# A change to a kernel

A Trainium2 kernel in raw Bass. Each change is traced through the code before it is run; then its result is given, and at the end why.

## The inputs

The reference program's inputs, by name, type and shape:

~~~text
x: float32 [3125, 64]
src: int32 [100000]
dst: int32 [100000]
edge_attr_16: float32 [100000, 16]
edge_attr_32: float32 [100000, 32]
edge_type_3: int32 [100000]
node_type_2: int32 [3125]
L0_gnn_W1: float32 [2, 64, 64]
L0_gnn_b1: float32 [2, 64]
L0_gnn_W2: float32 [2, 64, 64]
L0_gnn_b2: float32 [2, 64]
L0_gnn_W3: float32 [2, 64, 64]
L0_gnn_b3: float32 [2, 64]
L0_gnn_W4: float32 [2, 64, 64]
L0_gnn_b4: float32 [2, 64]
L0_gnn_W5: float32 [3, 16, 64]
L0_gnn_b5: float32 [3, 64]
L1_gnn_We: float32 [32, 64]
L1_gnn_be: float32 [64]
L1_gnn_Wm: float32 [64, 64]
L1_gnn_bm: float32 [64]
~~~

## The kernel

This version passes the check below. Parts that the changes do not touch are left out, as marked.

~~~python
import concourse.bass as bass
from concourse import mybir
from contextlib import ExitStack
N_NODES = 3125
N_EDGES = 100000
C = 64
F0, F1 = 16, 32
T_EDGE = 3
P = 128
NP = 125
NT = N_NODES // NP
CH = 512
TILES = CH // P
CHUNKS = 2 * -(-N_EDGES // (4 * CH))
HALF = CHUNKS * CH
EP = 2 * HALF
ROW = 256
ROWS = EP // ROW
PER_P = EP // P
CUT_ROW = 2 * (HALF - 1)
DUMP = EP
# ... lines 22 to 28 stand in the diff
ZEROS = 28
ZEROS_EARLY = 10
WHOLE = NP // 16 * 16
# ... lines 32 to 34 left out
SPLIT = 2
KT = (NT + SPLIT - 1) // SPLIT
KHALF = (KT + 1) // 2
PE_J = TILES - 1
PE_EDGES = 2 * P
PAIR_EDGES = 2 * PE_EDGES
RING1 = 4
SLOTS = 4
# ... lines 43 to 46 left out
PICK_SLOTS = 4
PICKS = len(range(0, CHUNKS, 2))
def gnn_program(nc, t, out):
    f32, bf16, f16, i32 = mybir.dt.float32, mybir.dt.bfloat16, mybir.dt.float16, mybir.dt.int32
    ALU, ACT, AX = mybir.AluOpType, mybir.ActivationFunctionType, mybir.AxisListType
    ctx = ExitStack()
    with ctx:
        def sb(name, shape, dt=f32):
            return ctx.enter_context(nc.sbuf_tensor(name, shape, dt))
# ... lines 56 to 59 left out
        def sems(name):
            return [sem(f"{name}_{s}") for s in range(2)]
        def scratch(name, shape, dt=f32):
            return nc.dram_tensor(name, shape, dt).ap()
        d_keep = scratch("d_keep", [1, EP], bf16)
        d_pen = scratch("d_pen", [1, EP], bf16)
        d_type = scratch("d_type", [1, EP], bf16)
        d_slot = scratch("d_slot", [CHUNKS, PE_EDGES], f16)
        d_part = scratch("d_part", [CHUNKS, PE_EDGES], f16)
        d_pick = scratch("d_pick", [CHUNKS, PE_EDGES], f16)
# ... lines 70 to 84 stand in the diff
        slot_of = sb("slot_of", [P, KT])
        pick_of = sb("pick_of", [NP, NT])
        sel = sb("sel", [P, 2, 3 * C])
# ... lines 88 to 90 left out
        wm = sb("wm", [C + 1, C])
        late_all = sb("late", [NP, KT * PAIR_EDGES // 2])
        late = late_all[:, 0:NT * 2 * C].rearrange("p (i q c) -> p i q c", q=2, c=C)
        xT = late[0:C + 1, :, :, :].rearrange("p i q c -> p (i q c)")[:, 0:N_NODES]
        typed = [sb(f"typed{k}", [P, 2, NT, C]) for k in range(2)]
# ... lines 96 to 104 left out
        row_i = sb("row_i", [P, NT], i32)
        block1 = sb("block1", [P, NT * ROW])
        found_all = block1[:, :].bitcast(i32).rearrange("p (i k) -> p i k", i=NT)
        found = found_all[0:NP, :, :]
        ntype_all = sb("ntype_i", [NP, N_NODES], i32)
# ... lines 110 to 114 left out
        end = sb("end", [NP, NT])
        start = sb("start", [NP, NT])
# ... lines 117 to 122 stand in the diff
        mid = sb("mid", [NP, 2])
        mid_same = sb("mid_same", [NP, 1])
        cross = sb("cross", [NP, NT])
        not_cross = sb("not_cross", [NP, NT])
        fix = sb("fix", [16, C])
        mb_col = sb("mb_col", [NP, 1])
        lane_i = sb("lane_i", [C, 1], i32)
        lane = sb("lane", [C, 1])
        mb_i = sb("mb_i", [C, 1], i32)
# ... lines 132 to 146 left out
        feat = [sb(f"feat{s}", [P, CH]) for s in range(2)]
        featm = [sb(f"featm{s}", [P, CH]) for s in range(2)]
# ... lines 149 to 152 left out
        prod = [sb(f"prod{s}", [P, CH]) for s in range(2)]
# ... lines 154 to 160 left out
        before, y, down, mexp = h3d, q2_sb, msg, run
# ... lines 162 to 183 left out
        both_parts = typed[0][0:NP, :, :, :].rearrange("p a i c -> p (a i c)").bitcast(bf16)
        table0 = [part.rearrange("p (i c) -> p i c", c=2 * C)
                  for part in (both_parts[:, 0:NT * 2 * C], both_parts[:, NT * 2 * C:2 * NT * 2 * C], ntype_all[:, :].bitcast(bf16)[:, 0:NT * 2 * C])]
        left0 = typed[1][0:NP, :, :, :].rearrange("p a i c -> p (a i c)").rearrange("p (i c) -> p i c", c=2 * C)
        feat1 = feat + featm
        relu = relu + [prod[0][:, :]]
        own = [b[:, :, :].rearrange("p j c -> p (j c)") for b in inj]
# ... lines 191 to 197 stand in the diff
        var = sb("var", [NP, NT])
        std = sb("std", [NP, NT])
        rstd = sb("rstd", [NP, NT])
# ... lines 201 to 207 stand in the diff
        p_pick = [wide[1][:, s * CH:s * CH + PE_EDGES] for s in range(2)]
        p_inj, p_num, p_prob, p_out0 = bank
        p_m, p_decay, p_out1 = bank[0:3], bank[3], wide[0]
        p_hot = [wide[1][:, s * CH:(s + 1) * CH] for s in range(2)]
        s_const, s_nodes, s_edges = sem("s_const"), sem("s_nodes"), sem("s_edges")
        s_wzero, s_weights, s_ones = sem("s_wzero"), sem("s_weights"), sem("s_ones")
# ... lines 214 to 216 left out
        s_h24, s_h3, s_rowlists, s_lists = sem("s_h24"), sem("s_h3"), sem("s_rowlists"), sem("s_lists")
        s_row_i, s_end, s_shift = sem("s_row_i"), sem("s_end"), sem("s_shift")
        s_first_i, s_last_i, s_injzero, s_inj = sem("s_first_i"), sem("s_last_i"), sem("s_injzero"), sem("s_inj")
        s_fix, s_fixed, s_mbcol, s_mbps, s_mb_i = sem("s_fix"), sem("s_fixed"), sem("s_mbcol"), sem("s_mbps"), sem("s_mb_i")
# ... lines 221 to 231 left out
        s_cut, s_square, s_squared, s_var, s_sqrt, s_x1, s_x1_out = (sem("s_cut"), sem("s_square"), sem("s_squared"),
                                                                      sem("s_var"), sem("s_sqrt"), sem("s_x1"), sem("s_x1_out"))
        s_got = [sem(f"s_got_{g}") for g in range(GROUPS)]
# ... lines 235 to 245 left out
        s_mb, s_maxwide, s_maxps, s_dmx, s_wgt = (sem("s_mb"), sem("s_maxwide"),
                                                                  sem("s_maxps"), sem("s_dmx"), sem("s_wgt"))
        s_feats, s_fT, s_fTsb, s_y = sem("s_feats"), sem("s_fT"), sem("s_fTsb"), sem("s_y")
# ... lines 249 to 254 stand in the diff
            return 16 * 2 * tiles_of(b) * len(range(b, CHUNKS, RING))
        pairs0 = [len(range(s, PICKS, 2)) for s in range(2)]
        slots0 = [16 * len(range(b, PICKS, PICK_SLOTS)) for b in range(SLOTS)]
        def wait(eng, semaphore, count):
            if count > 0:
                eng.wait_ge(semaphore, count)
        @block.sync
        def _(sp):
            sp.dma_start(keys[:, :], t["keys"].to_broadcast([NP, ROWS])).then_inc(s_keys, 16)
            sp.dma_start(xT[0:C], t["xT"]).then_inc(s_nodes, 16)
            sp.dma_start(ntype_i[:, :], t["node_type"].to_broadcast([C + 1, N_NODES])).then_inc(s_nodes, 16)
# ... lines 266 to 270 left out
            sp.dma_start(ident[:, :], t["ident"]).then_inc(s_const, 16)
# ... lines 272 to 281 left out
            sp.dma_start(wm[0:C, :], t["Wm"]).then_inc(s_weights, 16)
            sp.dma_start(wm[C:C + 1, :], t["bm"]).then_inc(s_weights, 16)
            flat = d_inj[0:EP, :].rearrange("(z p r) c -> z p (r c)", z=ZEROS, p=P)
            sp.wait_ge(s_zeros, 1)
            sp.wait_ge(s_nodes, 16 * 8)
            for z in range(ZEROS_EARLY):
                sp.dma_start(flat[z], zeros[:, :]).then_inc(s_injzero, 16)
# ... lines 289 to 294 stand in the diff
                sp.dma_start(of_node[a:b], H[a:b, :, C:3 * C]).then_inc(s_h24, 16)
            def load_features0(s, r, of_edge):
                wait(sp, masked[s], r)
                for h in range(2):
                    sp.dma_start(types[s][h * C:(h + 1) * C, :],
                                 d_type[:, bass.ds(of_edge[h], CH)].to_broadcast([C, CH])).then_inc(feat_in[s], 16)
                    sp.dma_start(feat[s][h * C:h * C + T_EDGE * F0, :],
                                 t["ea16x3T"][:, bass.ds(of_edge[h], CH)]).then_inc(feat_in[s], 16)
            def load_keep(s, r, of_edge):
                wait(sp, keep_copied[s], r)
                wait(sp, h3_ready[s], r)
                for h in range(2):
                    sp.dma_start(keep[s][h * C:(h + 1) * C, :],
                                 d_keep[:, bass.ds(of_edge[h], CH)].to_broadcast([C, CH])).then_inc(keep_in[s], 16)
            def load_inj(s, r, of_inj):
                wait(sp, injT[s], r)
                sp.dma_start(inj[s][:, :, :], d_inj[bass.ds(of_inj, 2 * CH), :]
# ... lines 312 to 319 stand in the diff
            sp.wait_ge(s_h24, 32)
            for z in range(ZEROS_EARLY, ZEROS):
                sp.dma_start(flat[z], zeros[:, :]).then_inc(s_injzero, 16)
            def load_pick(u):
                if u >= PICK_SLOTS:
                    sp.wait_ge(hot_ready[u % 2], 2 * ((u - PICK_SLOTS) // 2 + 1))
                sp.dma_start(pick_slots[u % PICK_SLOTS], d_pick[2 * u:2 * u + 1, :].to_broadcast([P, PE_EDGES])).then_inc(slots_in[u % PICK_SLOTS], 16)
# ... lines 327 to 330 left out
            sp.wait_ge(s_fix, 16)
# ... lines 332 to 343 left out
            def load_slots(u):
                if u >= SLOTS:
                    sp.wait_ge(hot_ready[u % 2], 2 * (pairs0[u % 2] + (u - SLOTS) // 2 + 1))
                sp.dma_start(slots[u % SLOTS], d_slot[2 * u:2 * u + 2, :].rearrange("(o a) e -> o (a e)", o=1)
                             .to_broadcast([P, PAIR_EDGES])).then_inc(slots_in[u % SLOTS], 16)
            def load_parts(u):
                sp.wait_ge(own_ready[u % 2], pairs0[u % 2] + u // 2)
                sp.dma_start(parts[u % 2], d_part[2 * u:2 * u + 2, :].rearrange("(o a) e -> o (a e)", o=1)
                             .to_broadcast([P, PAIR_EDGES])).then_inc(parts_in[u % 2], 16)
# ... lines 353 to 360 left out
            sp.dma_start(cut0[:, :], d_run0[CUT_ROW:CUT_ROW + 1, :].to_broadcast([NP, C])).then_inc(s_cut, 16)
            def load_features1(c):
                if c >= FEATS1:
                    sp.wait_ge(z_ready[c % 2], (c - FEATS1) // 2 + 1)
                for h in range(2):
# ... lines 366 to 372 stand in the diff
                                 d_pen[:, bass.ds(of_edge[h], CH)].to_broadcast([C, CH])).then_inc(keep_in[s], 16)
            sp.wait_ge(s_ones1, 1)
            for c in range(FEATS1):
                load_features1(c)
            for c in range(2):
# ... lines 378 to 385 stand in the diff
                if c % 2 == 0 and c // 2 + 2 < PAIRS:
                    load_parts(c // 2 + 2)
# ... lines 388 to 391 left out
            for s in range(2):
                sp.wait_ge(stored[s], 16 * 2 * EACH)
# ... lines 394 to 401 stand in the diff
            pool.iota(node_i[:, :], pattern=[[1, NT]], base=0, channel_multiplier=NT).then_inc(s_iota, 1)
            pool.iota(lane_i[:, :], pattern=[[0, 1]], base=0, channel_multiplier=HALF).then_inc(s_iota, 1)
            pool.iota(slot_i[:, :], pattern=[[1, KT]], base=0, channel_multiplier=KT).then_inc(s_iota, 1)
# ... lines 405 to 417 stand in the diff
                if c == 2:
                    pool.wait_ge(s_end, 1)
                if c >= RING:
                    pool.wait_ge(q2_ready[c % 2], (c - RING) // 2 + 1)
                for h in range(2):
                    for j in range(tiles_of(c)):
                        at = h * TILES + j
                        pool.indirect_dma_start(out=ring[c % RING][:, j, h, :], out_offset=None, in_=d_h24,
                                                in_offset=bass.IndirectOffsetOnAxis(ap=idx[:, c, at:at + 1], axis=0)).then_inc(got_rows[c % RING], 16)
            def gather1(c):
                if c >= RING1:
                    pool.wait_ge(z_ready[c % 2], (c - RING1) // 2 + 1)
                for h in range(2):
                    for j in range(PE_J):
                        at = h * TILES + j
                        pool.indirect_dma_start(out=rows1[c % RING1][:, j, h, :], out_offset=None, in_=d_x1,
                                                in_offset=bass.IndirectOffsetOnAxis(ap=idx[:, c, at:at + 1], axis=0)).then_inc(got_rows[c % RING1], 16)
# ... lines 435 to 438 left out
            pool.indirect_dma_start(out=fix[:, :], out_offset=None, in_=d_h3,
                                    in_offset=bass.IndirectOffsetOnAxis(ap=mid_i[0:16, 1:2], axis=0)).then_inc(s_fix, 16)
            pool.wait_ge(s_injzero, 16 * ZEROS)
            pool.wait_ge(s_first_i, 1)
            for i in range(NT):
                pool.indirect_dma_start(out=d_inj, out_offset=bass.IndirectOffsetOnAxis(ap=first_i[:, i:i + 1], axis=0),
                                        in_=H_all[:, i, 3 * C:4 * C], in_offset=None).then_inc(s_inj, 16)
# ... lines 446 to 456 stand in the diff
            pool.wait_ge(s_mb_i, 1)
            for s in range(2):
                pool.wait_ge(max_out[s], 32 * (CHUNKS // 2))
            for q, of_edge in ((1, d_before), (2, d_own)):
                pool.indirect_dma_start(out=max_ab[:, q:q + 1], out_offset=None, in_=of_edge,
# ... lines 462 to 470 stand in the diff
                act.dma_start(w_nodes[0:C, :, a:b], t["W" + name].rearrange("t f h -> f t h")).then_inc(s_nodes, 16)
                act.dma_start(w_nodes[C:C + 1, :, a:b], t["b" + name].rearrange("(a t) h -> a t h", a=1)).then_inc(s_nodes, 16)
            act.dma_start(mid_i[:, :], t["mid"].to_broadcast([NP, 2])).then_inc(s_keys, 16)
# ... lines 474 to 476 left out
            for n, i in enumerate(range(NT_DVE, NT)):
# ... lines 478 to 481 left out
            for i in range(NT):
                act.wait_ge(s_proj, i + 1)
                act.activation(H[:, i, :], bank[i % 4][0:NP, 0:4 * C], ACT.Copy).then_inc(s_sel, 1)
# ... lines 485 to 487 left out
            act.activation(slot_rows, bank[3][0:CHUNKS, 0:2 * PE_EDGES], ACT.Copy).then_inc(s_slot_rows, 1)
            act.activation(pick_rows, bank[1][0:CHUNKS, 0:PE_EDGES], ACT.Copy).then_inc(s_slot_rows, 1)
# ... lines 490 to 495 left out
            act.activation(table0[0], H[:, :, C:3 * C], ACT.Copy).then_inc(s_rounded, 1)
# ... lines 497 to 506 left out
            def copy_keep(s, r, c):
                act.wait_ge(keep_in[s], 32 * (r + 1))
                wait(act, run_ready[s], r)
                act.activation(keep_late[s][:, :], keep[s][:, :], ACT.Copy).then_inc(keep_copied[s], 1)
            def copy_q2(s, r, c):
                act.wait_ge(q2_ready[s], r + 1)
                wait(act, msg_ready[s], r)
                act.activation(q2_sb[s][:, :], q_sum[s], ACT.Copy).then_inc(q2_copied[s], 1)
            def copy_picked(u):
                act.wait_ge(picked[u % 2], u // 2 + 1)
                wait(act, q2_ready[0], u - 1)
                act.activation(picked_sb[u % 2], p_pick[u % 2], ACT.Copy).then_inc(own_ready[u % 2], 1)
            def store0(s, r, c):
                act.wait_ge(runT[s], r + 1)
                wait(act, stored[s], 16 * r)
                act.activation(stage0[s][:, :, :].rearrange("p j c -> p (j c)"), p_out0[:, :], ACT.Copy).then_inc(staged[s], 1)
                act.wait_ge(staged[s], r + 1)
                act.dma_start(d_run0[bass.ds(2 * CH * c, 2 * CH), :].rearrange("(p j h) c -> p j (h c)", j=TILES, h=2),
                              stage0[s][:, :, :]).then_inc(stored[s], 16)
            copy_picked(0)
            for c in range(CHUNKS + 2):
# ... lines 528 to 530 left out
                if c % 2 == 0 and c // 2 + 1 < PICKS:
                    copy_picked(c // 2 + 1)
                if chunk_of(c - 2):
# ... lines 534 to 542 stand in the diff
            act.activation(table[0][:, 0:NT, :], x1, ACT.Copy).then_inc(s_rounded, 1)
            act.wait_ge(s_left, 3)
            act.activation(table[1][:, 0:NT, :], across, ACT.Copy).then_inc(s_rounded, 1)
# ... lines 546 to 552 left out
            def decays(s, r, c):
# ... lines 554 to 556 left out
                wait(act, n_run[s], r)
# ... lines 558 to 568 left out
            def store1(s, r, c):
                act.wait_ge(stored[s], 16 * (EACH + r))
                for q in range(2):
                    act.wait_ge(runT[s], EACH + 2 * r + q + 1)
                    act.activation(stage1[s][:, :, :, q, :], p_out1[:, q * CH:(q + 1) * CH].rearrange("p (j h c) -> p j h c", j=TILES, h=2),
                                   ACT.Copy).then_inc(staged[s], 1)
# ... lines 575 to 583 left out
                if c + 2 < CHUNKS:
                    messages(*chunk_of(c + 2))
# ... lines 586 to 596 stand in the diff
            pe.wait_ge(s_nodes, 16 * 8)
            pe.wait_ge(s_typed, 2)
            for i in range(NT):
                if i >= 4:
                    pe.wait_ge(s_sel, i - 3)
                for k in range(2):
                    ins = pe.matmul(bank[i % 4][0:NP, 0:4 * C], x_typed[k][:, i:N_NODES:NT], w_nodes[:, k, :],
# ... lines 604 to 610 stand in the diff
            for q in range(4):
                ins = pe.matmul(bank[3][0:CHUNKS, q * P:(q + 1) * P], columns[:, q // 2, q % 2, :], ident[:, :], is_transpose=True,
                                start=True, stop=True)
            for h in range(2):
# ... lines 615 to 621 stand in the diff
                rows = [ring[c % RING][:, j, :, :].rearrange("p h c -> p (h c)") for j in range(TILES)]
                for j in range(tiles_of(c)):
                    ins = pe.matmul(q_sum[s][:, j:CH:TILES], rows[j][:, which:4 * C:2], ident[:, :], is_transpose=True,
                                    start=False, stop=True, skip_group_check=True)
                if c % 2 == 0:
                    u = c // 2
                    for h in range(2):
                        ins = pe.matmul(q_sum[s][:, PE_J:CH:TILES], sel[:, which, (1 - h) * C:(3 - h) * C], picked_sb[u % 2][:, h * P:(h + 1) * P],
                                        start=False, stop=True, skip_group_check=True)
                return ins
            def pick0(u, half):
                s = u % 2
                pe.wait_ge(hot_ready[s], 2 * (u // 2) + half + 1)
                if half == 0:
                    wait(pe, own_ready[s], u // 2)
                for k in range(half * NT_FIRST, NT if half else NT_FIRST):
                    for n in range(3):
                        ins = pe.matmul(p_pick[s], table0[n][:, k, :], hot0[s][:, k, :],
                                        start=(k == 0 and n == 0), stop=(k == NT - 1 and n == 2), skip_group_check=True)
                if half:
                    ins.then_inc(picked[s], 1)
            def project0(s, r, c):
                pe.wait_ge(masked[s], r + 1)
                wait(pe, q2_copied[s], r)
# ... lines 646 to 653 left out
                for j in range(TILES):
                    ins = pe.matmul(p_inj[:, j:CH:TILES], inj[s][:, j, :], ident[:, :], is_transpose=True,
# ... lines 656 to 660 left out
            def numerator(s, r, c):
# ... lines 662 to 666 left out
                for j in range(TILES):
                    ins = pe.matmul(p_num[:, j * P:(j + 1) * P], prod[s][:, j:CH:TILES], ident[:, :], is_transpose=True,
                                    start=True, stop=True)
                ins.then_inc(num_ready[s], 1)
            def turn_prob(s, r, c):
# ... lines 672 to 674 left out
                for j in range(TILES):
                    ins = pe.matmul(p_prob[:, j:CH:TILES], prob_wide[s][:, j, :, :].rearrange("p h c -> p (h c)"), ident[:, :],
                                    is_transpose=True, start=True, stop=True)
                ins.then_inc(probT[s], 1)
            def turn_run(s, r, c):
# ... lines 680 to 684 left out
                for j in range(TILES):
                    ins = pe.matmul(p_out0[:, j * P:(j + 1) * P], run[s][:, j:CH:TILES], ident[:, :], is_transpose=True,
# ... lines 687 to 698 left out
            def project1(s, r, c):
# ... lines 700 to 704 left out
                for j in range(PE_J):
                    pe.matmul(p_m[c % 3][:, j:CH:TILES], rows1[c % RING1][:, j, :, :].rearrange("p h c -> p (h c)"), ident[:, :],
                              is_transpose=True, start=False, stop=True, skip_group_check=True)
                u = c // 2
                pe.wait_ge(own_ready[u % 2], pairs0[u % 2] + u // 2 + 1)
                for h in range(2):
                    at = s * PE_EDGES + h * P
                    ins = pe.matmul(p_m[c % 3][:, PE_J:CH:TILES], merge[:, h, :], own[u % 2][:, at:at + P],
                                    start=False, stop=True, skip_group_check=True)
                ins.then_inc(z_ready[s], 1)
            def pick(u, half):
# ... lines 716 to 719 left out
                for k in range(half * KHALF, KT if half else KHALF):
                    for q in range(3):
                        ins = pe.matmul(p_hot[s], table[q][:, SPLIT * k:SPLIT * (k + 1), :].rearrange("p b c -> p (b c)"), hot[s][:, k, :],
                                        start=(k == 0 and q == 0), stop=(k == KT - 1 and q == 2), skip_group_check=True)
                if half:
                    ins.then_inc(picked[s], 1)
            def turn1(s, r, c):
                for q, (src, ready) in enumerate(((run_s[s], s_run[s]), (run_n[s], n_run[s]))):
# ... lines 728 to 730 left out
                    for j in range(TILES):
                        ins = pe.matmul(p_out1[:, q * CH + j * P:q * CH + (j + 1) * P], src[:, j:CH:TILES], ident[:, :],
                                        is_transpose=True, start=True, stop=True)
                    ins.then_inc(runT[s], 1)
# ... lines 735 to 745 left out
            pe.wait_ge(s_maxwide, 1)
            for b in range(2):
# ... lines 748 to 767 stand in the diff
            def then(ins):
                linked[0] += 1
                ins.then_inc(s_vec, 1)
                dve.wait_ge(s_vec, linked[0])
            def nodes_of(ap):
                return ap.unsqueeze(2).to_broadcast([NP, ap.shape[1], C])
            def channels_of(ap, tiles=NT):
                return ap.unsqueeze(1).to_broadcast([NP, tiles, C])
            def edge_row(edge):
                then(dve.tensor_scalar(in_row[:, :], edge[:, :], float(HALF), float(1 - 2 * HALF), ALU.is_ge, ALU.mult))
                then(dve.scalar_tensor_tensor(tmp_n[:, :], edge[:, :], 2.0, in_row[:, :], ALU.mult, ALU.add))
            dve.memset(zeros[:, :], 0.0).then_inc(s_zeros, 1)
# ... lines 780 to 782 left out
            dve.tensor_scalar(node_half[:, :], node[:, :], -1.0, -0.5, ALU.mult, ALU.add).then_inc(s_half, 1)
            then(dve.memset(xT[C:C + 1], 1.0))
# ... lines 785 to 790 stand in the diff
            then(dve.tensor_tensor(w24[:, :, :, 0], w24[:, :, :, 0], w24[:, :, :, 1], ALU.subtract))
            for k in range(2):
                dve.scalar_tensor_tensor(x_typed[k], ntype_i[:, :], float(k), xT, ALU.is_equal, ALU.mult).then_inc(s_typed, 1)
            dve.wait_ge(s_keys, 32)
            for i in range(NT_DVE):
                ins = dve.tensor_scalar(le[i % 4][:, :], keys[:, :], node[:, i:i + 1], 0.0, ALU.is_le, ALU.add,
                                        accum_out=full_rows[:, i:i + 1])
                if i % 4 == 3:
                    then(ins)
# ... lines 800 to 802 left out
            dve.tensor_copy(row_i[0:NP, :], full_rows[:, :]).then_inc(s_row_i, 1)
# ... lines 804 to 807 left out
            dve.tensor_scalar(pen_r[:, :], dst_step[:, :], BIG, None, ALU.mult).then_inc(s_rowlists, 1)
# ... lines 809 to 820 left out
            then(dve.tensor_scalar(node_columns, edge, float(-MIDDLE), None, ALU.add))
            then(dve.tensor_scalar(pick_of[:, :], node[:, :], float(-MIDDLE), None, ALU.add))
            then(dve.tensor_scalar(whole, edge, 1.0 / NT, -0.5 + 0.5 / NT, ALU.mult, ALU.add))
            rounded(whole)
            then(dve.scalar_tensor_tensor(rest, whole, float(-NT), edge, ALU.mult, ALU.add))
            then(dve.tensor_scalar(columns[:, 1], rest, 0.5, -0.25, ALU.mult, ALU.add))
            rounded(columns[:, 1])
# ... lines 828 to 834 stand in the diff
                    then(ins)
            dve.scalar_tensor_tensor(end[:, :], full_rows[:, :], float(ROW), in_row[:, :], ALU.mult, ALU.add).then_inc(s_end, 1)
            dve.wait_ge(s_end, 1)
# ... lines 838 to 845 stand in the diff
            dve.wait_ge(s_shift, 16)
            then(dve.tensor_tensor(has_edges[:, :], end[:, :], start[:, :], ALU.is_gt))
            edge_row(start)
            then(dve.tensor_tensor(tmp_n[:, :], tmp_n[:, :], has_edges[:, :], ALU.mult))
            then(dve.tensor_scalar(in_row[:, :], has_edges[:, :], -1.0, 1.0, ALU.mult, ALU.add))
            then(dve.scalar_tensor_tensor(in_row[:, :], node[:, :], float(DUMP), in_row[:, :], ALU.add, ALU.mult))
# ... lines 852 to 858 stand in the diff
            dve.wait_ge(s_const, 16 * 4)
            then(dve.memset(merge[:, :, :], 0.0))
            for h in range(2):
                for b in range(SPLIT):
                    at = slice(b * C, (b + 1) * C)
                    then(dve.tensor_copy(merge[at, h, h * C:(h + 1) * C], ident[at, at]))
            then(dve.memset(sel[:, :, :], 0.0))
            for which in range(2):
                then(dve.tensor_copy(sel[:, which, C:2 * C], ident[:, which:P:2]))
# ... lines 868 to 871 left out
            def one_hot0(u, half):
                s = u % 2
                if half == 0:
                    dve.wait_ge(slots_in[u % PICK_SLOTS], 16 * (u // PICK_SLOTS + 1))
                    wait(dve, picked[s], u // 2)
                for k in range(half * NT_FIRST, NT if half else NT_FIRST):
                    ins = dve.tensor_scalar(hot0[s][:, k, :], pick_slots[u % PICK_SLOTS][0:NP, :], pick_of[:, k:k + 1], None, ALU.is_equal)
                ins.then_inc(hot_ready[s], 1)
# ... lines 880 to 893 left out
            def products(s, r, c):
# ... lines 895 to 903 left out
                dve.scalar_tensor_tensor(prod[s][:, :], h3d[s][:, :], 0.25, q_sum[s], ALU.mult, ALU.mult).then_inc(prod_ready[s], 1)
            def probabilities(s, r, c):
# ... lines 906 to 908 left out
                dve.reciprocal(inv[s][:, :, :], total[s][:, :, :]).then_inc(softmax_step[s], 1)
                dve.wait_ge(softmax_step[s], 3 * r + 3)
                wait(dve, wide_ready[s], r)
                dve.tensor_tensor(prob[s][:, :, :, :], expo[s][:, :, :, :], inv[s][:, :, :].unsqueeze(3), ALU.mult).then_inc(prob_ready[s], 1)
            def message_sums(s, r, c):
                dve.wait_ge(probT[s], r + 1)
                dve.wait_ge(q2_copied[s], r + 1)
                dve.tensor_tensor(p_prob[:, :], p_prob[:, :], q2_sb[s][:, :], ALU.mult).then_inc(msg_ready[s], 1)
# ... lines 917 to 920 left out
                wait(dve, runT[s], r)
                dve.tensor_tensor_scan(run[s][:, :], keep_late[s][:, :], p_prob[:, :], run[1 - s][:, CH - 1:CH],
                                       ALU.mult, ALU.add).then_inc(run_ready[s], 1)
            for u, half in ((0, 0), (0, 1), (1, 0)):
                one_hot0(u, half)
            for c in range(-1, CHUNKS + 2):
                for work, d in ((score_parts, -1), (mask, 1), (products, 0), (probabilities, -1), (message_sums, -2)):
                    if chunk_of(c + d):
                        work(*chunk_of(c + d))
                u, half = (c + 4) // 2, c % 2
# ... lines 931 to 937 stand in the diff
                dve.wait_ge(s_squared, first + g + 1)
                then(dve.tensor_reduce(var[:, at], sq[:, at, :], AX.X, ALU.add))
                dve.tensor_scalar(var[:, at], var[:, at], 1.0 / C, LN_EPS, ALU.mult, ALU.add).then_inc(s_var, 1)
                dve.wait_ge(s_sqrt, first + g + 1)
                then(dve.reciprocal(rstd[:, at], std[:, at]))
                return dve.tensor_tensor(x1[:, at, :], centred[:, at, :], nodes_of(rstd[:, at]), ALU.mult)
            for s in range(2):
                dve.memset(feat[s][:, :], 1.0)
                dve.memset(featm[s][:, :], 1.0)
# ... lines 947 to 949 left out
            def one_hot(u, half):
# ... lines 951 to 954 left out
                for k in range(half * KHALF, KT if half else KHALF):
                    ins = dve.tensor_scalar(hot[s][:, k, :], slots[u % SLOTS][0:NP, :], slot_of[0:NP, k:k + 1], None, ALU.is_equal)
                ins.then_inc(hot_ready[s], 1)
            def of_part(u):
# ... lines 959 to 961 left out
                wait(dve, z_ready[1], u - 1)
                dve.scalar_tensor_tensor(own[s], parts[s], half_sum[:, 1:2], p_hot[s], ALU.is_equal, ALU.mult).then_inc(own_ready[s], 1)
# ... lines 964 to 969 left out
            then(dve.tensor_tensor(acc[:, :, :], x_sb[:, :, :], H[:, :, 0:C], ALU.add))
            dve.wait_ge(s_cut, 16)
            then(dve.tensor_tensor(across, channels_of(cut0[:, :]), nodes_of(cross[:, :]), ALU.mult))
# ... lines 973 to 981 stand in the diff
            dve.wait_ge(s_rounded, 3)
            dve.tensor_tensor(across, x1, table[0][:, 0:NT, :], ALU.subtract).then_inc(s_left, 1)
            dve.wait_ge(s_rounded, 4)
            dve.tensor_tensor(table[2][:, 0:NT, :], across, table[1][:, 0:NT, :], ALU.subtract).then_inc(s_left, 1)
            def maxima(s, r, c):
                dve.wait_ge(relu_ready[s], r + 1)
                wait(dve, max_out[s], 32 * r)
# ... lines 989 to 999 left out
                wait(dve, updown_ready[s], 2 * r)
                dve.tensor_tensor(y[s][:, :], p_m[c % 3][:, :], before[s][:, :], ALU.subtract).then_inc(y_ready[s], 1)
            def summands(s, r, c):
                dve.wait_ge(expm_ready[s], r + 1)
                dve.wait_ge(before_ready[s], r + 1)
                dve.scalar_tensor_tensor(mexp[s][:, :], p_m[c % 3][:, :], EPS, expm[s][:, :],
                                         ALU.add, ALU.mult).then_inc(mexp_ready[s], 1)
            def sums(s, r, c):
# ... lines 1008 to 1012 left out
                dve.tensor_tensor_scan(run_s[s][:, :], p_decay[:, :], expm[s][:, :], run_s[1 - s][:, CH - 1:CH],
                                       ALU.mult, ALU.add).then_inc(s_run[s], 1)
# ... lines 1015 to 1017 left out
                dve.tensor_tensor_scan(run_n[s][:, :], p_decay[:, :], mexp[s][:, :], run_n[1 - s][:, CH - 1:CH],
                                       ALU.mult, ALU.add).then_inc(n_run[s], 1)
# ... lines 1020 to 1031 left out
            dve.wait_ge(s_mb, 32)
            then(dve.tensor_tensor(max_ab[:, 0:1], before[1][0:C, CH - 1:CH], p_m[(CHUNKS - 1) % 3][0:C, CH - 1:CH], ALU.max))
            then(dve.tensor_tensor(max_ab[:, 1:2], max_ab[:, 1:2], max_ab[:, 2:3], ALU.max))
            dve.tensor_copy(max_ab_wide[:, :, :], max_ab[:, 0:2].unsqueeze(2).to_broadcast([C, 2, NP])).then_inc(s_maxwide, 1)
            dve.wait_ge(s_maxps, 1)
            then(dve.tensor_copy(mx[:, :, :], bank[2][0:NP, 0:2 * C].rearrange("p (q c) -> p q c", q=2)))
            then(dve.tensor_tensor(mm[:, :], mx[:, 0, :], mx[:, 1, :], ALU.max))
# ... lines 1039 to 1061 stand in the diff
                if g >= 1:
                    normalised(g - 1)
            normalised(GROUPS - 1)
# ... lines 1065 to 1108 left out
~~~

## The check

Each version is built for the chip and then run in the instruction-level simulator with its race detector on. The run must end, and the outputs must be finite and agree with the reference within bounds. A version can fail by a data race, a semaphore race, a deadlock, NaN or inf, wrong values, a read of memory that it has not written, or a refusal by the build. The simulator fills memory that was never written with NaN and refuses most reads of bytes that still belong to an earlier tile.

## Change 1, to the kernel above

~~~diff
--- before.py
+++ after.py
@@ -22,7 +22,8 @@
 EPS = 1e-7
 LN_EPS = 1e-5
 GROUPS = 5
-GT = NT // GROUPS
+BOUNDS = (0, 6, 12, 18, 23, 25)
+BATCH = 4
 NT_DVE = 8
 RING = 8
 AHEAD = 5
@@ -70,15 +71,15 @@
         d_h24 = scratch("d_h24", [N_NODES, 2 * C])
         d_h3 = scratch("d_h3", [N_NODES, C])
         d_inj = scratch("d_inj", [EP + P * NT, C])
-        d_run0 = scratch("d_run0", [EP, C])
+        d_run0 = scratch("d_run0", [EP + 1, C])
         d_x1 = scratch("d_x1", [N_NODES, C])
-        d_run1 = scratch("d_run1", [EP, 2 * C])
+        d_run1 = scratch("d_run1", [EP + 1, 2 * C])
         d_before = scratch("d_before", [C * HALF, 1])
         d_own = scratch("d_own", [C * HALF, 1])
         ident = sb("ident", [P, P])
         half_sum = sb("half_sum", [P, 2])
         type_of_row = sb("type_of_row", [P, 1])
-        ones = sb("ones", [NP, C])
+        ones = sb("ones", [NP, P])
         zeros = sb("zeros", [P, 1792])
         merge = sb("merge", [P, 2, P])
         slot_i = sb("slot_i", [P, KT], i32)
@@ -117,6 +118,9 @@
         has_edges = sb("has_edges", [NP, NT])
         last = sb("last", [NP, NT])
         last_i = sb("last_i", [P, NT], i32)
+        last1_i = sb("last1_i", [P, NT], i32)
+        last_row = sb("last_row", [NP, NT])
+        cross_i = sb("cross_i", [P, 1], i32)
         tmp_n = sb("tmp_n", [NP, NT])
         first_i = sb("first_i", [P, NT], i32)
         mid_i = sb("mid_i", [NP, 2], i32)
@@ -191,7 +195,6 @@
         acc, x1 = (typed[0][0:NP, a, :, :] for a in range(2))
         got0_all = typed[1][:, 0, :, :]
         got0, across = got0_all[0:NP, :, :], typed[1][0:NP, 1, :, :]
-        far_part = typed[1][0:NP, :, :, :].rearrange("p a i c -> p (a i c)").rearrange("p (i q c) -> p i q c", q=2, c=C)
         sq, centred = H[:, :, 2 * C:3 * C], H[:, :, 3 * C:4 * C]
         cut0 = sb("cut0", [NP, C])
         mean = sb("mean", [NP, NT])
@@ -201,7 +204,10 @@
         got1 = H[:, :, 0:2 * C].rearrange("p i (q c) -> p i q c", q=2)
         cut1, mx, dmx, wgt = (b[:, :].bitcast(f32)[:, 0:2 * C].rearrange("p (q c) -> p q c", q=2) for b in le)
         mm = sign[0][:, :].bitcast(f32)[:, 0:C]
-        featsT = [sb(f"featsT{s}", [C + 1, NP]) for s in range(2)]
+        featsT = [[b[0:C + 1, 0:BATCH * NP] for b in pair] for pair in (feat, featm)]
+        cross_all = prod[1][:, 0:2 * C]
+        cross_sums = cross_all[0:NP, :].rearrange("p (q c) -> p q c", q=2)
+        base = typed[1][0:NP, 0, :, :]
         wide = [pb(f"wide{s}", 2 * CH) for s in range(2)]
         bank = [pb(f"bank{b}", CH) for b in range(4)]
         q_sum = [wide[0][:, s * CH:(s + 1) * CH] for s in range(2)]
@@ -249,6 +255,15 @@
         block = ctx.enter_context(nc.Block())
         def chunk_of(c):
             return (c % 2, c // 2, c) if 0 <= c < CHUNKS else None
+        def nodes_at(g):
+            return slice(BOUNDS[g], BOUNDS[g + 1])
+        def size(g):
+            return BOUNDS[g + 1] - BOUNDS[g]
+        def group_of(i):
+            return sum(i >= b for b in BOUNDS[1:])
+        def batches(g):
+            return [(g, n, a, min(a + BATCH, size(g))) for n, a in enumerate(range(0, size(g), BATCH))]
+        batches_to = [sum(len(batches(k)) for k in range(g)) for g in range(GROUPS + 1)]
         def tiles_of(c):
             return PE_J if c % 2 == 0 else TILES
         def rows_of_stage0(b):
@@ -289,6 +304,10 @@
             sp.wait_ge(s_rowlists, 3)
             for dst, src in ((d_keep, keep_r), (d_pen, pen_r), (d_type, type_r)):
                 sp.dma_start(dst.rearrange("a (p b) -> (a p) b", p=P), src[:, :]).then_inc(s_lists, 16)
+            sp.wait_ge(s_ones, 3)
+            sp.dma_start(d_run0[EP:EP + 1, :], zeros[0:1, 0:C]).then_inc(s_lists, 16)
+            sp.dma_start(d_run1[EP:EP + 1, 0:C], ones[0:1, 0:C]).then_inc(s_lists, 16)
+            sp.dma_start(d_run1[EP:EP + 1, C:2 * C], zeros[0:1, 0:C]).then_inc(s_lists, 16)
             of_node = d_h24.rearrange("(p i) c -> p i c", i=NT)
             sp.wait_ge(s_sel, NT)
             for a, b in ((0, WHOLE), (WHOLE, NP)):
@@ -312,8 +331,7 @@
                              .rearrange("(p j h) c -> p j (h c)", j=TILES, h=2)).then_inc(inj_in[s], 16)
             def halves(c):
                 return [c * CH, c * CH + HALF]
-            sp.wait_ge(s_lists, 48)
-            sp.wait_ge(s_ones, 5)
+            sp.wait_ge(s_lists, 96)
             for c in range(2):
                 load_features0(c, 0, halves(c))
                 load_keep(c, 0, halves(c))
@@ -366,7 +384,7 @@
                     sp.dma_start(feat1[c % FEATS1][h * C:h * C + F1, :],
                                  t["ea32T"][:, bass.ds(halves(c)[h], CH)]).then_inc(feat1_in[c % FEATS1], 16)
             def load_pen(s, r, of_edge):
-                sp.wait_ge(s_lists, 48)
+                sp.wait_ge(s_lists, 96)
                 wait(sp, before_ready[s], r)
                 for h in range(2):
                     sp.dma_start(keep[s][h * C:(h + 1) * C, :],
@@ -378,8 +396,7 @@
                 load_pen(c, 0, halves(c))
             for g in range(GROUPS):
                 sp.wait_ge(s_x1, g + 1)
-                sp.dma_start(d_x1.rearrange("(p i) c -> p i c", i=NT)[:, g * GT:(g + 1) * GT, :],
-                             x1[:, g * GT:(g + 1) * GT, :]).then_inc(s_x1_out, 16)
+                sp.dma_start(d_x1.rearrange("(p i) c -> p i c", i=NT)[:, nodes_at(g), :], x1[:, nodes_at(g), :]).then_inc(s_x1_out, 16)
             for c in range(CHUNKS):
                 if c % 2 == 0 and c // 2 + SLOTS < PAIRS:
                     load_slots(c // 2 + SLOTS)
@@ -394,8 +411,7 @@
             sp.dma_start(cut1[:, :, :], d_run1[CUT_ROW:CUT_ROW + 1, :].rearrange("a (q c) -> a q c", q=2).to_broadcast([NP, 2, C])).then_inc(s_cut, 16)
             for g in range(GROUPS):
                 sp.wait_ge(s_x1, GROUPS + g + 1)
-                sp.dma_start(out.rearrange("(p i) c -> p i c", i=NT)[:, g * GT:(g + 1) * GT, :],
-                             x1[:, g * GT:(g + 1) * GT, :]).then_inc(s_x1_out, 16)
+                sp.dma_start(out.rearrange("(p i) c -> p i c", i=NT)[:, nodes_at(g), :], x1[:, nodes_at(g), :]).then_inc(s_x1_out, 16)
             sp.wait_ge(s_x1_out, 2 * 16 * GROUPS)
         @block.gpsimd
         def _(pool):
@@ -405,13 +421,12 @@
             pool.memset(w5[:, :], 0.0).then_inc(s_wzero, 1)
             pool.memset(we[:, :], 0.0).then_inc(s_wzero, 1)
             for s in range(2):
-                pool.memset(featsT[s][:, :], 1.0).then_inc(s_ones, 1)
                 pool.memset(feat[s][:, :], 1.0).then_inc(s_ones, 1)
             pool.memset(ones[:, :], 1.0).then_inc(s_ones, 1)
             pool.wait_ge(s_row_i, 1)
             for i in range(NT):
                 pool.indirect_dma_start(out=found_all[:, i, :], out_offset=None, in_=t["dst"],
-                                        in_offset=bass.IndirectOffsetOnAxis(ap=row_i[:, i:i + 1], axis=0)).then_inc(s_got[i // GT], 16)
+                                        in_offset=bass.IndirectOffsetOnAxis(ap=row_i[:, i:i + 1], axis=0)).then_inc(s_got[group_of(i)], 16)
             def gather0(c):
                 if c in (0, RING):
                     pool.wait_ge(s_idx[c // RING], 16)
@@ -446,11 +461,12 @@
             for c in range(AHEAD, CHUNKS):
                 gather0(c)
             pool.wait_ge(s_last_i, 1)
+            pool.wait_ge(s_lists, 96)
             for s in range(2):
                 pool.wait_ge(stored[s], 16 * (CHUNKS // 2))
             for i in range(NT):
                 pool.indirect_dma_start(out=got0_all[:, i, :], out_offset=None, in_=d_run0,
-                                        in_offset=bass.IndirectOffsetOnAxis(ap=last_i[:, i:i + 1], axis=0)).then_inc(s_got[i // GT], 16)
+                                        in_offset=bass.IndirectOffsetOnAxis(ap=last_i[:, i:i + 1], axis=0)).then_inc(s_got[group_of(i)], 16)
             pool.wait_ge(s_x1_out, 16 * GROUPS)
             for c in range(CHUNKS):
                 gather1(c)
@@ -462,9 +478,11 @@
                                         in_offset=bass.IndirectOffsetOnAxis(ap=mb_i[:, 0:1], axis=0)).then_inc(s_mb, 16)
             for s in range(2):
                 pool.wait_ge(stored[s], 16 * 2 * EACH)
+            pool.indirect_dma_start(out=cross_all, out_offset=None, in_=d_run1,
+                                    in_offset=bass.IndirectOffsetOnAxis(ap=cross_i[:, 0:1], axis=0)).then_inc(s_fix, 16)
             for i in range(NT):
                 pool.indirect_dma_start(out=H_all[:, i, 0:2 * C], out_offset=None, in_=d_run1,
-                                        in_offset=bass.IndirectOffsetOnAxis(ap=last_i[:, i:i + 1], axis=0)).then_inc(s_got[i // GT], 16)
+                                        in_offset=bass.IndirectOffsetOnAxis(ap=last1_i[:, i:i + 1], axis=0)).then_inc(s_got[group_of(i)], 16)
         @block.scalar
         def _(act):
             for name, a, b in (("24", C, 3 * C), ("3", 3 * C, 4 * C), ("1", 0, C)):
@@ -534,9 +552,9 @@
                     store0(*chunk_of(c - 2))
             def square_and_root(g, first):
                 act.wait_ge(s_square, first + g + 1)
-                act.activation(sq[:, g * GT:(g + 1) * GT, :], centred[:, g * GT:(g + 1) * GT, :], ACT.Square).then_inc(s_squared, 1)
+                act.activation(sq[:, nodes_at(g), :], centred[:, nodes_at(g), :], ACT.Square).then_inc(s_squared, 1)
                 act.wait_ge(s_var, first + g + 1)
-                act.activation(std[:, g * GT:(g + 1) * GT], var[:, g * GT:(g + 1) * GT], ACT.Sqrt).then_inc(s_sqrt, 1)
+                act.activation(std[:, nodes_at(g)], var[:, nodes_at(g)], ACT.Sqrt).then_inc(s_sqrt, 1)
             for g in range(GROUPS):
                 square_and_root(g, 0)
             act.wait_ge(s_x1, GROUPS)
@@ -586,11 +604,11 @@
             act.wait_ge(s_dmx, 1)
             act.activation(wgt[:, :, :], dmx[:, :, :], ACT.Exp).then_inc(s_wgt, 1)
             for g in range(GROUPS):
-                for i in range(g * GT, (g + 1) * GT):
-                    act.wait_ge(s_fT, i + 1)
-                    if i >= 2:
-                        act.wait_ge(s_y, i - 1)
-                    act.activation(featsT[i % 2][0:C, :], bank[i % 2][0:C, 0:NP], ACT.Copy).then_inc(s_fTsb, 1)
+                if g >= 2:
+                    act.wait_ge(s_y, g - 1)
+                for _, n, a, b in batches(g):
+                    act.wait_ge(s_fT, batches_to[g] + n + 1)
+                    act.activation(featsT[g % 2][n][0:C, 0:(b - a) * NP], bank[n][0:C, 0:(b - a) * NP], ACT.Copy).then_inc(s_fTsb, 1)
                 square_and_root(g, GROUPS)
         @block.tensor
         def _(pe):
@@ -604,7 +622,7 @@
                                     start=(k == 0), stop=(k == 1))
                 ins.then_inc(s_proj, 1)
             pe.wait_ge(s_sel, NT)
-            pe.wait_ge(s_ones, 5)
+            pe.wait_ge(s_ones, 3)
             pe.wait_ge(s_mbcol, 1)
             pe.wait_ge(s_const, 16 * 4)
             pe.wait_ge(s_columns, 1)
@@ -615,7 +633,7 @@
                 ins = pe.matmul(bank[1][0:CHUNKS, h * P:(h + 1) * P], node_columns[:, h, :], ident[:, :], is_transpose=True,
                                 start=True, stop=True)
             ins.then_inc(s_columnsT, 1)
-            pe.matmul(bank[2][0:C, 0:1], ones[:, :], mb_col[:, :], start=True, stop=True).then_inc(s_mbps, 1)
+            pe.matmul(bank[2][:, 0:1], ones[:, :], mb_col[:, :], start=True, stop=True).then_inc(s_mbps, 1)
             pe.wait_ge(s_weights, 16 * 10)
             pe.wait_ge(s_mb_i, 1)
             def add_rows(s, c, which):
@@ -748,20 +766,23 @@
                 ins = pe.matmul(bank[2][0:NP, b * C:(b + 1) * C], max_ab_wide[:, b, :], ident[0:C, 0:C],
                                 start=True, stop=True)
             ins.then_inc(s_maxps, 1)
-            for i in range(NT):
-                g = i // GT
+            for g in range(GROUPS):
                 pe.wait_ge(s_feats, g + 1)
-                if i >= 2:
-                    pe.wait_ge(s_fTsb, i - 1)
-                pe.matmul(bank[i % 2][0:C, 0:NP], acc[:, i, :], ident[0:NP, 0:NP], is_transpose=True,
-                          start=True, stop=True).then_inc(s_fT, 1)
+                for _, n, a, b in batches(g):
+                    wait(pe, s_fTsb, batches_to[g])
+                    for k in range(a, b):
+                        ins = pe.matmul(bank[n][0:C, (k - a) * NP:(k - a + 1) * NP], acc[:, BOUNDS[g] + k, :], ident[0:NP, 0:NP], is_transpose=True,
+                                        start=True, stop=True)
+                    ins.then_inc(s_fT, 1)
                 if g >= 2:
                     pe.wait_ge(s_square, GROUPS + g - 1)
-                at = slice(i % GT * C, (i % GT + 1) * C)
-                pe.matmul(wide[g % 2][0:NP, at], ident[0:NP, 0:NP], x1[:, i, :], start=True, stop=True)
-                pe.wait_ge(s_fTsb, i + 1)
-                pe.matmul(wide[g % 2][0:NP, at], featsT[i % 2][:, :], wm[:, :], start=False, stop=True,
-                          skip_group_check=True).then_inc(s_y, 1)
+                for _, n, a, b in batches(g):
+                    pe.wait_ge(s_fTsb, batches_to[g] + n + 1)
+                    for k in range(a, b):
+                        pe.matmul(wide[g % 2][0:NP, k * C:(k + 1) * C], ident[0:NP, 0:NP], x1[:, BOUNDS[g] + k, :], start=True, stop=True)
+                        ins = pe.matmul(wide[g % 2][0:NP, k * C:(k + 1) * C], featsT[g % 2][n][:, (k - a) * NP:(k - a + 1) * NP], wm[:, :],
+                                        start=False, stop=True, skip_group_check=True)
+                ins.then_inc(s_y, 1)
         @block.vector
         def _(dve):
             linked = [0]
@@ -785,6 +806,7 @@
             then(dve.memset(H_all[96:P, :, 3 * C:4 * C], 0.0))
             then(dve.memset(row_i[:, :], 0))
             then(dve.memset(last_i[:, :], 0))
+            then(dve.memset(last1_i[:, :], 0))
             then(dve.tensor_scalar(first_i[:, :], node_i[:, :], float(DUMP), None, ALU.add))
             dve.wait_ge(s_nodes, 16 * 8)
             w24 = w_nodes[:, :, C:3 * C].rearrange("p t (c n) -> p t c n", n=2)
@@ -828,7 +850,7 @@
             then(dve.scalar_tensor_tensor(columns[:, 0], whole, float(KT), columns[:, 1], ALU.mult, ALU.add))
             dve.scalar_tensor_tensor(columns[:, 1], columns[:, 1], -2.0, rest, ALU.mult, ALU.add).then_inc(s_columns, 1)
             for i in range(NT):
-                dve.wait_ge(s_got[i // GT], 16 * GT)
+                dve.wait_ge(s_got[group_of(i)], 16 * size(group_of(i)))
                 ins = dve.tensor_scalar(le[i % 4][:, 0:ROW], found[:, i, :], node[:, i:i + 1], 0.0, ALU.is_le, ALU.add,
                                         accum_out=in_row[:, i:i + 1])
                 if i % 4 == 3 or i == NT - 1:
@@ -838,8 +860,7 @@
             then(dve.tensor_copy(start[:, 1:NT], end[:, 0:NT - 1]))
             then(dve.tensor_scalar(last[:, :], end[:, :], -1.0, 0.0, ALU.add, ALU.max))
             edge_row(last)
-            dve.tensor_copy(last_i[0:NP, :], tmp_n[:, :]).then_inc(s_last_i, 1)
-            dve.wait_ge(s_last_i, 1)
+            then(dve.tensor_scalar(last_row[:, :], tmp_n[:, :], float(-EP), None, ALU.add))
             then(dve.scalar_tensor_tensor(tmp_n[:, :], last[:, :], float(-HALF), cross[:, :], ALU.add, ALU.mult))
             dve.tensor_reduce(mb_col[:, :], tmp_n[:, :], AX.X, ALU.add).then_inc(s_mbcol, 1)
             dve.wait_ge(s_mbcol, 1)
@@ -852,7 +873,12 @@
             then(dve.tensor_tensor(tmp_n[:, :], tmp_n[:, :], in_row[:, :], ALU.add))
             dve.tensor_copy(first_i[0:NP, :], tmp_n[:, :]).then_inc(s_first_i, 1)
             dve.wait_ge(s_mbps, 1)
+            dve.tensor_scalar(cross_i[:, :], bank[2][:, 0:1], 2.0, 1.0, ALU.mult, ALU.add)
             dve.tensor_tensor(mb_i[:, :], bank[2][0:C, 0:1], lane[:, :], ALU.add).then_inc(s_mb_i, 1)
+            then(dve.tensor_tensor(last_row[:, :], last_row[:, :], has_edges[:, :], ALU.mult))
+            then(dve.tensor_scalar(last_i[0:NP, :], last_row[:, :], float(EP), None, ALU.add))
+            then(dve.tensor_tensor(last_row[:, :], last_row[:, :], not_cross[:, :], ALU.mult))
+            dve.tensor_scalar(last1_i[0:NP, :], last_row[:, :], float(EP), None, ALU.add).then_inc(s_last_i, 1)
             for s in range(2):
                 dve.memset(h3d[s][:, :], 0.0)
                 then(dve.memset(run[s][:, :], 0.0))
@@ -931,7 +957,7 @@
                 if u < PICKS:
                     one_hot0(u, half)
             def layer_norm(src, g, first):
-                at = slice(g * GT, (g + 1) * GT)
+                at = nodes_at(g)
                 then(dve.tensor_reduce(mean[:, at], src, AX.X, ALU.add))
                 then(dve.tensor_scalar(mean[:, at], mean[:, at], 1.0 / C, None, ALU.mult))
                 dve.tensor_tensor(centred[:, at, :], src, nodes_of(mean[:, at]), ALU.subtract).then_inc(s_square, 1)
@@ -973,9 +999,8 @@
             dve.tensor_tensor(acc[:, :, :], acc[:, :, :], across, ALU.add).then_inc(s_ones1, 1)
             dve.wait_ge(s_ones1, 1)
             for g in range(GROUPS):
-                at = slice(g * GT, (g + 1) * GT)
-                dve.wait_ge(s_got[g], 2 * 16 * GT)
-                then(dve.tensor_tensor(got0[:, at, :], got0[:, at, :], nodes_of(has_edges[:, at]), ALU.mult))
+                at = nodes_at(g)
+                dve.wait_ge(s_got[g], 2 * 16 * size(g))
                 then(dve.tensor_tensor(acc[:, at, :], acc[:, at, :], got0[:, at, :], ALU.add))
                 layer_norm(acc[:, at, :], g, 0).then_inc(s_x1, 1)
             dve.wait_ge(s_x1, GROUPS)
@@ -1039,23 +1064,26 @@
             dve.tensor_tensor(dmx[:, :, :], mx[:, :, :], mm[:, :].unsqueeze(1).to_broadcast([NP, 2, C]), ALU.subtract).then_inc(s_dmx, 1)
             dve.wait_ge(s_wgt, 1)
             dve.wait_ge(s_cut, 32)
-            then(dve.tensor_tensor(late[:, :, 0, :], channels_of(wgt[:, 1, :]), nodes_of(cross[:, :]), ALU.mult))
-            then(dve.tensor_tensor(late[:, :, 0, :], late[:, :, 0, :], nodes_of(not_cross[:, :]), ALU.add))
-            then(dve.tensor_tensor(late[:, :, 1, :], late[:, :, 0, :], nodes_of(has_edges[:, :]), ALU.mult))
-            then(dve.tensor_tensor(cut1[:, :, :], cut1[:, :, :], wgt[:, 0:1, :].to_broadcast([NP, 2, C]), ALU.mult))
-            for q in range(2):
-                then(dve.tensor_tensor(far_part[:, :, q, :], channels_of(cut1[:, q, :]), nodes_of(cross[:, :]), ALU.mult))
+            dve.wait_ge(s_fix, 32)
+            dve.tensor_tensor(cut1[:, :, :], cut1[:, :, :], wgt[:, 0:1, :].to_broadcast([NP, 2, C]), ALU.mult)
+            then(dve.tensor_tensor(cross_sums, cross_sums, wgt[:, 1:2, :].to_broadcast([NP, 2, C]), ALU.mult))
+            then(dve.tensor_tensor(cross_sums, cross_sums, cut1[:, :, :], ALU.add))
+            then(dve.reciprocal(mm[:, :], cross_sums[:, 0, :]))
+            then(dve.tensor_tensor(mm[:, :], mm[:, :], cross_sums[:, 1, :], ALU.mult))
+            for n in range(2):
+                dve.memset(feat[n][C:C + 1, :], 1.0)
+                then(dve.memset(featm[n][C:C + 1, :], 1.0))
             def features_of(g):
-                at = slice(g * GT, (g + 1) * GT)
-                dve.wait_ge(s_got[g], 3 * 16 * GT)
-                then(dve.tensor_tensor(got1[:, at, :, :], got1[:, at, :, :], late[:, at, :, :], ALU.mult))
-                then(dve.tensor_tensor(got1[:, at, :, :], got1[:, at, :, :], far_part[:, at, :, :], ALU.add))
+                at = nodes_at(g)
+                then(dve.tensor_tensor(base[:, at, :], channels_of(mm[:, :], size(g)), nodes_of(cross[:, at]), ALU.mult))
+                then(dve.tensor_tensor(base[:, at, :], base[:, at, :], x1[:, at, :], ALU.add))
+                dve.wait_ge(s_got[g], 3 * 16 * size(g))
                 then(dve.reciprocal(acc[:, at, :], got1[:, at, 0, :]))
                 then(dve.tensor_tensor(acc[:, at, :], got1[:, at, 1, :], acc[:, at, :], ALU.mult))
-                dve.tensor_tensor(acc[:, at, :], x1[:, at, :], acc[:, at, :], ALU.add).then_inc(s_feats, 1)
+                dve.tensor_tensor(acc[:, at, :], base[:, at, :], acc[:, at, :], ALU.add).then_inc(s_feats, 1)
             def normalised(g):
-                dve.wait_ge(s_y, (g + 1) * GT)
-                ins = layer_norm(wide[g % 2][0:NP, 0:GT * C].rearrange("p (i c) -> p i c", c=C), g, GROUPS)
+                dve.wait_ge(s_y, g + 1)
+                ins = layer_norm(wide[g % 2][0:NP, 0:size(g) * C].rearrange("p (i c) -> p i c", c=C), g, GROUPS)
                 ins.then_inc(s_x1, 1)
             for g in range(GROUPS):
                 features_of(g)
~~~

### Trace

1. Hunks in order.
 - Constants: `GT` goes; `BOUNDS`, `BATCH` enter.
 - `d_run0`, `d_run1` gain row EP; `ones` widens to [125,128].
 - New `last1_i`, `last_row`, `cross_i`; `far_part` and the old `featsT` go.
 - `featsT` becomes views of `feat`/`featm`; `cross_all` a view of `prod[1]`; `base` a view of `typed[1]`.
 - New helpers `nodes_at`, `size`, `group_of`, `batches`, `batches_to`.
 - SP: three fills of row EP on `s_lists` (48 to 96); `s_ones` 5 to 3; node slices by group.
 - Pool: two memsets go; `s_got` by group; wait on `s_lists`; gather of `cross_all` on `s_fix`; third gather through `last1_i`.
 - ACT and PE: final loops run in batches of up to four nodes on banks 0 and 1.
 - DVE: row indices, `s_last_i` moved later, crossing merge, `features_of`, `normalised`.

2. Groups. Sizes are 6, 6, 6, 5, 2, total 25 = NT. `group_of(5)`=0, `group_of(6)`=1, `group_of(24)`=4. `s_got[0]` takes 96 per gather, and the waits are 96, 192, 288; group 4 waits for 32, 64, 96. The second gather starts after `s_last_i`, which follows the DVE waits on the first round. The third follows layer 1, which needs `s_x1_out`, so it comes after the second-round waits. No wait can be met by a foreign increment.

3. `s_ones`. Pool now increments for `feat[0]`, `feat[1]` and `ones`: 3. SP and PE wait for 3. SP's earlier wait also covers `feat` before `load_features0`. These memsets precede `pool.wait_ge(s_row_i, 1)`. The lines left out may hold other waits on this semaphore; the printed ones agree.

4. `s_lists`. Six DMAs give 96, and every printed wait asks for all 96, so partial completion is never read as an order. Sources: `zeros` was waited on by `sp.wait_ge(s_zeros, 1)`, `ones` by `s_ones` 3. Row EP of `d_run0` becomes zeros, of `d_run1` (1,0). Pool waits for 96 before gathering either. Row EP is in bounds of EP+1, and the chunk stores stop at EP−1.

5. Row indices. `edge_row(last)` leaves the row in `tmp_n`, and `last_row` = row−EP is saved before `tmp_n` is reused. `edge_row` writes only `in_row` and `tmp_n`, so `last` is intact for the crossing sum. Later `last_row*has_edges + EP` gives the row, or EP with no edges; `has_edges` was written after `s_shift`. Times `not_cross`, it gives EP for the crossing node too. All integers are far below 2^24, hence exact. Partitions 125 to 127 hold 0 from the memsets, a valid row. `cross` was read before this point; where `not_cross` is written is left out.

6. Is `cross_i` ordered? It has no increment of its own, but the next DVE instruction `mb_i` increments `s_mb_i`, and Pool waits on that. The VectorE queue is strict FIFO, and the Trainium skill describes each next op starting after the pipe drains unless it is not held; the one danger stated there is a close same-engine read of fresh bytes, and `mb_i` reads none of `cross_i`. Between them lies the whole of layer 0 before Pool reads `cross_i`. Value: `mb_col` sums `last-HALF`; 2·that+1 is exactly `edge_row` for an edge at or past HALF. The matmul has lhsT `ones` [125,128], moving [125,1], output [128,1]: legal. PE reuses bank 2 only after `s_mb_i`, which follows both reads.

7. Could moving `s_last_i` close a cycle? DVE now needs `s_mbps` first, but it already waited there before `s_mb_i`. Pool's printed wait comes after the scatters and all `gather0`, which do not wait on `s_last_i`. No cycle.

8. `cross_all` in `prod[1]`. Pool writes it after both `stored` counts reach `16*2*EACH`, when every edge chunk's work has drained through to its store. `s_fix` then reaches 32; SP's wait for 16 is long past, since later loads follow it. DVE waits for 32 and also `s_cut` 32. The chain `cut1`, `cross_sums`, `mm` is linked by `then` at each dependent read; the unlinked `cut1` product is covered by the next linked op. `mm`'s old contents were last read by the `dmx` subtract, waited on through `s_wgt`.

9. Arithmetic. Crossing node: merged numerator over merged denominator in `mm`; its `got1` is (1,0), adding 0, and `base` = x1 + mm·cross. Other nodes: `got1` ratio plus x1. Empty nodes: 0/1. This is the old result without multiplying by masks. `base` lies in the first half of `typed[1]`, which `got0` used in layer 0; the removed `far_part` occupied the same bytes at this stage.

10. `featsT` in `feat`/`featm`. These are layer 1's feature buffers. Their last PE reads feed stored chunks; SP issues `cut1` after `stored`, and DVE memsets row 64 after `s_cut` 32. Partition start 64 is aligned. PE sees the ones row through `s_feats`, later on DVE than the memsets. ACT writes rows 0 to 63 only. Widths: 4·125 = 500 of 512, and at most two batches per group fit each pair.

11. Final loops. `batches_to` = [0,2,4,6,8,9]. g=0: PE transposes nodes 0-3 into bank 0 and 4-5 into bank 1, `s_fT` 1 then 2; ACT copies, `s_fTsb` 1, 2; PE projects, `s_y` 1. g=2: PE waits `s_fTsb` 4, so both banks are free. ACT waits `s_y` 1, so group 0 has left `featsT[0]`. PE waits `s_square` 6, so DVE has left `wide[0]`. g=4: one batch, `s_fT` 9, `s_fTsb` 9, `s_y` 5.

12. Deadlock? ACT copies group g after `square_and_root(g-1)`, which needs DVE's `normalised(g-1)`; that comes after `features_of(g)` and needs `s_y` g, already satisfied by PE's earlier group. For g=4, PE needs `s_square` 8, from `normalised(2)` in DVE trip 3. The loop advances.

13. PSUM. Six outputs of 64 columns end at 384, inside one bank. Each start matmul is followed at once by its accumulating partner; the next start clears only bits of finished sums. Transposes never accumulate, so sharing a bank is harmless. Banks 0 and 1 were last read as `p_m`, before `s_wgt`.

14. Space: about 460 bytes per partition enter, and the two old `featsT` of 500 bytes each leave. No growth.

15. Weighing: no printed line yields a fault. The riskiest access is the reuse of `feat` as transposed features, closed by `dve.wait_ge(s_cut, 32)` and by `act.wait_ge(s_y, g - 1)`. What remains is unseen uses of `GT`, `s_ones` or `s_lists`. The forecast is a pass.

Verdict before the run: it passes the check (chance of passing: 87 in 100).

### Result

The version passed the check. It also gave the right result on a Trainium2 chip.

## Why change 1 passed

A near version failed with a semaphore race:

~~~text
SemaphoreRace: Pool (I-6459) increments semaphore 246:s_mb from 32 to 48 and is not ordered after DVE (I-30399)'s wait for it >= 32, which can be met by Pool (I-6451) (incremented it to 16), Pool (I-6454) (incremented it to 32) and also by Pool (I-6454) (incremented it to 32) and this update: on hardware the wait may pass after either.
~~~

From that version to this one:

~~~diff
--- before.py
+++ after.py
@@ -480,5 +480,5 @@
                 pool.wait_ge(stored[s], 16 * 2 * EACH)
             pool.indirect_dma_start(out=cross_all, out_offset=None, in_=d_run1,
-                                    in_offset=bass.IndirectOffsetOnAxis(ap=cross_i[:, 0:1], axis=0)).then_inc(s_mb, 16)
+                                    in_offset=bass.IndirectOffsetOnAxis(ap=cross_i[:, 0:1], axis=0)).then_inc(s_fix, 16)
             for i in range(NT):
                 pool.indirect_dma_start(out=H_all[:, i, 0:2 * C], out_offset=None, in_=d_run1,
@@ -1065,5 +1065,5 @@
             dve.wait_ge(s_wgt, 1)
             dve.wait_ge(s_cut, 32)
-            dve.wait_ge(s_mb, 48)
+            dve.wait_ge(s_fix, 32)
             dve.tensor_tensor(cut1[:, :, :], cut1[:, :, :], wgt[:, 0:1, :].to_broadcast([NP, 2, C]), ALU.mult)
             then(dve.tensor_tensor(cross_sums, cross_sums, wgt[:, 1:2, :].to_broadcast([NP, 2, C]), ALU.mult))
~~~

The easiest break is the completion signal of the new `cross_all` gather, which borrows an existing semaphore. It adds 16 to `s_fix`, which the earlier `fix` gather had taken to 16.

That is sound because the only other printed wait on it, `sp.wait_ge(s_fix, 16)`, is ordered before the new increment. SP issues the `d_x1` stores after that wait. Pool passes `pool.wait_ge(s_x1_out, 16 * GROUPS)` before its layer 1 gathers, hence before `cross_all`. The first 16 has therefore fully arrived before the second gather starts, and `dve.wait_ge(s_fix, 32)` can be met only by both.

The near version put the gather on `s_mb` instead. There the two `max_ab` gathers give 16 and 32, and DVE waits `dve.wait_ge(s_mb, 32)` before the `max_ab` maxima. Pool's third gather waits only for `stored`, which follows neither that DVE wait nor the increments of the two `max_ab` gathers. The message names exactly this: I-6459 raising `s_mb` from 32 to 48, unordered after I-30399's wait.

The rule comes from the message. The Trainium skill's DMA page supports it: increments of two DMAs in flight on one semaphore can fill a count early. Harm on a chip from the near version is not run.

The trace in hindsight. The forecast was right. Step 8 decided it: "SP's wait for 16 is long past, since later loads follow it" is the needed order, though it named neither `s_x1_out` nor the neighbouring `s_mb` as the unsafe choice.

Step 9 is false in "the old result without multiplying by masks": `features_of` still multiplies `mm` by `nodes_of(cross[:, at])`, as the step's own x1 + mm·cross shows.

Step 13 is false in "Transposes never accumulate": the Trainium skill's PSUM page says so of transposes of 1- or 2-byte elements, and `add_rows` and `project1` issue transposes with `start=False` to add onto a bank. Here the sharing is harmless because every transpose of the final loop has `start=True` and its own columns.

Step 6 is too narrow in "the one danger stated there": the same page also gives a hang between Vector instructions with no wait between them. It needs an instruction with two SBUF tensor inputs, and neither the `cross_i` nor the `mb_i` instruction has two.

These counts hold on recount: `batches_to` [0,2,4,6,8,9], 500 of 512 columns, 460 bytes entering.

Steps 3 and 5 left open unprinted waits on `s_ones` and the unprinted write of `not_cross`; the pass settles both for the simulator, and the correct chip result agrees.

To carry over. When an added DMA reuses a semaphore, list every earlier wait on that semaphore and check that a chain of waits orders each one, or the increments that it counts, before the issue of the new DMA.
